# A change to a kernel

A Trainium2 kernel in raw Bass. Each change is traced through the code before it is run; then its result is given, and at the end why.

## The inputs

From the reference program:

~~~python
kernel_name = 'mk_macaron_d2_jaxref_r8_463be0'
~~~

The reference program's inputs, by name, type and shape:

~~~text
L0_attn_x: float32 [1, 1024, 512]
L0_attn_bv_q: float32 [4, 128]
L0_attn_bv_k: float32 [4, 128]
L0_attn_bv_v: float32 [4, 128]
L0_ffn_Wq: float32 [64, 512]
L0_ffn_Wr: float32 [48, 64]
L0_ffn_aux_keys: float32 [128, 64]
L0_ffn_aux_values: float32 [128, 512]
L0_ffn_Wvd: float32 [32, 512]
L0_ffn_Wvu: float32 [512, 32]
L0_ffn_Wu1: float32 [128, 512]
L0_ffn_bu1: float32 [128]
L0_ffn_Wu2: float32 [1, 128]
L0_ffn_bu2: float32 [1]
L0_ffn_gate_w1: float32 []
L0_ffn_gate_bias: float32 []
L0_ffn_log_rel: float32 [128]
L1_attn_wq: float32 [512, 512]
L1_attn_wk: float32 [512, 512]
L1_attn_wv: float32 [512, 512]
L1_attn_wo: float32 [512, 512]
L1_ffn_gate_w: float32 [8, 512]
L1_ffn_w1: float32 [8, 800, 512]
L1_ffn_w2: float32 [8, 512, 800]
L1_ffn_w3: float32 [8, 800, 512]
~~~

## The kernel

This version passes the check below. Parts that the changes do not touch are left out, as marked.

~~~python
from contextlib import ExitStack
import numpy as np
import concourse.bass as bass
from concourse import mybir
ALU = mybir.AluOpType
ACT = mybir.ActivationFunctionType
AX = mybir.AxisListType
F32 = mybir.dt.float32
BF16 = mybir.dt.bfloat16
U32 = mybir.dt.uint32
P = 128
T, D = 1024, 512
NT = T // P
C = D // P
HT_ = T // 2
BOT, RDIM, NSLOT, VB = 64, 48, 128, 32
NH0 = 4
NH1, HD1 = 32, 16
GH = 4
NG = NH1 // GH
SLOTS = 6
KS = SLOTS * HD1
VC = HD1 + 1
HP = HD1 // 2
QRING = 4
NE, FF, TOPK = 8, 800, 2
SR = 32
NSTR = P // SR
NSTEP = -(-((T * TOPK + NE * (SR - 1)) // SR) // NSTR)
NBLK = NSTEP * NSTR
FH = FF // 2
# ... lines 32 to 35 left out
HOLE = -3.0e38
PSUM_F = 512
def macaron_program(nc, A, out, stages=6):
    ctx = ExitStack()
    with ctx:
        def sb(name, shape, dt=F32):
            return ctx.enter_context(nc.sbuf_tensor(name, shape, dt))
        def sem(name):
            return ctx.enter_context(nc.semaphore(name))
        X = sb("X", [P, NT, D])
        HH = sb("HH", [P, NT * D + C * T])
        H = HH[:, 0:NT * D].rearrange("p (i d) -> p i d", i=NT)
        HT = HH[:, NT * D:NT * D + C * T].rearrange("p (c t) -> p c t", c=C)
        ident = sb("ident", [P, P])
        identb = sb("identb", [P, P], BF16)
        mask_ts = sb("mask_ts", [P, P], BF16)
        mask_st = sb("mask_st", [P, P], BF16)
        tri = sb("tri", [P, P])
        ones = sb("ones", [P, P])
# ... lines 55 to 61 stand in the diff
        STAT = sb("STAT", [P, NT, 6])
        MV = sb("MV", [P, NT, 2])
        RS = sb("RS", [P, NT])
        VE = sb("VE", [P, NT])
        MH = sb("MH", [P, NT])
# ... lines 67 to 69 left out
        wqT = sb("wqT", [P, C, BOT])
        wu1T = sb("wu1T", [P, C, P])
        wu2T = sb("wu2T", [P, 1])
        LR = sb("LR", [P, NSLOT])
        MK = sb("MK", [BOT, 2 * NSLOT])
# ... lines 75 to 81 stand in the diff
            at = [0]
            def take(shape, dt=F32, parts=P):
                n = int(np.prod(shape))
                words = n if dt in (F32, U32) else (n + 1) // 2
                ap = arena[0:parts, at[0]:at[0] + words]
                at[0] += words
                assert at[0] <= ARENA_F, at[0]
# ... lines 89 to 96 left out
        PS = ctx.enter_context(nc.psum_tensor("PS", [P, 8, PSUM_F], F32))
        s_const = sem("s_const")
# ... lines 99 to 104 left out
        s_ht = sem("s_ht")
        c_dve, c_act, c_pool = sem("c_dve"), sem("c_act"), sem("c_pool")
        sems = {}
        def S(name):
            if name not in sems:
                sems[name] = sem(name)
            return sems[name]
        counts = {"dve": 0, "act": 0, "pool": 0}
        def chain(eng, key, s):
            def link(ins):
                counts[key] += 1
                ins.then_inc(s, 1)
                eng.wait_ge(s, counts[key])
                return ins
            return link
        def end_stage(eng, k, engines=4):
# ... lines 121 to 124 left out
        valuesT = take([C, NSLOT])
        wvdT = take([C, VB])
        wvuT = take([D], parts=VB)
# ... lines 128 to 138 left out
        ROTD = take([2 * NT, P])
        ROTR = arena[0:1, 13000:13000 + 2 * T]
        take = carve()
        XH = take([NT, D])
        qT = take([T], parts=BOT)
        gT = take([T])
        SCR = take([NT, NSLOT])
        ATT = take([NT, NSLOT])
        REP = take([NT, NSLOT])
        EW = take([NT, NSLOT])
# ... lines 149 to 155 left out
        HST = take([C, T])
# ... lines 157 to 159 left out
        XB = take([2, D])
        XBT = take([2, C, P])
        AC = take([FF])
        ACT_T = take([2, FC, P])
        ACT_R = take([2, SR])
        YB = take([2, D])
        W2B = take([D])
        W2_LAST = take([FC // 2, D])
        W13, W2A = [None] * NSTR, [None] * NSTR
        for j in (2, 0, 1):
            held = take([2 * C * FF + FC * D])
            W13[j] = held[:, 0:2 * C * FF].rearrange("p (a m c f) -> p a m c f", a=2, m=2, c=2)
            W2A[j] = [held[:, 2 * C * FF:2 * C * FF + FC * D].rearrange("p (c d) -> p c d", d=D)]
            if j == 0:
# ... lines 174 to 194 stand in the diff
                names = "abcdefg"[:len(shape)]
                ap = ap.rearrange(f"p ({' '.join(names)}) -> p {' '.join(names)}",
# ... lines 197 to 230 stand in the diff
        CS = take([2, T])
        MST = take([T], BF16)
        MP = take([2, GH, NT])
        NM = take([NT, GH])
        M3 = take([NT, GH, 3], BF16)
        REC = take([4 * GH])
        QT = take([QRING, GH, T], BF16)
        KT = take([QRING, GH, T], BF16)
        WQKV = take([3, C, D])
# ... lines 240 to 245 left out
        WO = CS.rearrange("p n t -> p (n t)").rearrange("p (c d) -> p c d", c=C)
        OT = HT[:, 0, :].rearrange("p (a t) -> p a t", a=2)
        MASKW = U[:].bitcast(BF16)
        OTM = H
        OTT = HT
# ... lines 251 to 253 left out
        def cols(J, i):
            return max(J * HT_, i * P), (J + 1) * HT_
        STEPS0 = [(h, J, i) for h in range(NH0) for J in range(2) for i in range(4 * J + 4)]
        SMALL_LOADS = [
# ... lines 258 to 279 stand in the diff
            link(eng.tensor_scalar(b_alpha, b_alpha, 1.0 / P, None, ALU.mult))
            link(eng.tensor_scalar(b_abs, binds, 0.0, 2.0, ALU.is_ge, ALU.mult))
            link(eng.tensor_scalar(b_abs, b_abs, 1.0, None, ALU.subtract))
            for n in range(3):
                link(eng.scalar_tensor_tensor(b_hard[:, n, :], b_abs[:, n, :], b_alpha[:, n:n + 1], binds[:, n, :],
                                              ALU.mult, ALU.subtract))
            link(eng.tensor_tensor(b_hard, b_hard, binds, ALU.add))
            eng.tensor_tensor(b_qk, b_hard[:, 0, :], b_hard[:, 1, :], ALU.mult).then_inc(S("s_binds"), 1)
# ... lines 288 to 294 left out
            eng.tensor_copy(QKB[:], PS[:, 4, 0:NH0])
            link(eng.tensor_copy(VBR[:], PS[:, 5, :]))
# ... lines 297 to 302 stand in the diff
            for n, rows in ((0, cosv), (1, sinv)):
                for i in range(NT):
# ... lines 305 to 311 stand in the diff
            eng.iota(by_stream[:], [[SR * NSTEP, NSTR - 1]], base=SR * NSTEP, channel_multiplier=0,
                     allow_small_or_imprecise_dtypes=True).then_inc(S("s_iota"), 1)
        def pe_init(eng):
            eng.wait_ge(s_const, N_CONST)
            for c in range(C):
                mm = eng.matmul(PS[0:VB, 0, 0:NSLOT], wvdT[:, c, :], valuesT[:, c, :], start=(c == 0), stop=(c == C - 1))
            mm.then_inc(S("s_pre1"), 1)
            eng.matmul(PS[0:RDIM, 2, 0:NSLOT], wrT, keysT, start=True, stop=True).then_inc(S("s_pre1"), 1)
            eng.wait_ge(S("s_pre1c"), 1)
            eng.matmul(PS[:, 1, :], a1, wvuT, start=True, stop=True).then_inc(S("s_pre2"), 1)
            eng.matmul(PS[0:BOT, 3, 0:NSLOT], wr, rk, start=True, stop=True).then_inc(S("s_pre2"), 1)
            eng.wait_ge(S("s_binds"), 1)
            eng.transpose(PS[:, 4, 0:NH0], b_qk, ident[0:NH0, 0:NH0]).then_inc(S("s_pre2"), 1)
            for h in range(NH0):
                mm = eng.matmul(PS[:, 5, h * P:(h + 1) * P], headsel[:, h, :], b_hard[:, 2, :], start=True, stop=True)
            mm.then_inc(S("s_pre2"), 1)
# ... lines 328 to 332 left out
            for i in range(NT):
                mm = eng.matmul(PS[0:1, i // 4, (i % 4) * P:(i % 4 + 1) * P], ones[:, 0:1], ROTD[:, NT + i, :],
# ... lines 335 to 337 left out
        def dve_front(eng, link, k):
            if k == 0:
                eng.wait_ge(s_xin, 16 * NT)
            for J in range(2):
                for i in range(4 * J, 4 * J + 4):
                    ins = eng.bn_stats(STAT[:, i, :], X[:, i, :])
# ... lines 344 to 513 left out
        def dve_attn0(eng, link, k):
# ... lines 515 to 518 left out
            for h in range(NH0):
                for J in range(2):
# ... lines 521 to 529 left out
                    ins = eng.tensor_tensor(xs, xs, OV0[:, g % 2, :].rearrange("p (a d) -> p a d", a=4), ALU.add)
            link(ins)
        xg_in = [sem("xg_in0"), sem("xg_in1")]
# ... lines 533 to 540 left out
        def up_in(eng, j, a, e, cond=None):
# ... lines 542 to 544 left out
        def down_in(eng, j, e, cond=None):
            at = 0
# ... lines 547 to 552 left out
        def tail_in(eng, j, e, cond=None):
# ... lines 554 to 560 left out
            down_in(eng, j, guess(j))
        def sp_moe(eng, k, f):
# ... lines 563 to 569 stand in the diff
                eng.wait_ge(s_h, NT * k + i + 1)
                eng.dma_start(HD[i * P:(i + 1) * P, :], H[:, i, :]).then_inc(S("s_hd"), 16)
# ... lines 572 to 578 stand in the diff
            late = None
            for p in range(NSTEP + 1):
                if p < NSTEP:
# ... lines 582 to 588 stand in the diff
                            eng.wait_ge(w13_in[a], N13 * (LOADS * f + 1))
                        elif a == 0:
# ... lines 591 to 593 left out
                        for j in range(NSTR):
# ... lines 595 to 608 left out
        def rows_back(eng, i, j):
            eng.dma_start(YT[:, i, j, :], YS[1 + j * T + i * P:1 + j * T + (i + 1) * P, :]).then_inc(yl_in[i], 16)
# ... lines 611 to 624 stand in the diff
                eng.wait_ge(S("m_yc"), NSTEP * f + p + 1)
# ... lines 626 to 653 stand in the diff
                    for c in range(C):
                        if hf == 0 and c % 2 == 0:
                            eng.wait_ge(w13_in[c // 2], N13 * (LOADS * f + p + 2))
                        for m in range(2):
                            for j in range(NSTR):
                                mm = eng.matmul(PS[SR * j:SR * j + SR, 2 * hf + m, 0:FH],
# ... lines 660 to 662 left out
                        if hf == 1 and c == 1:
                            mm.then_inc(S("m_wf"), 1)
                    mm.then_inc(S("m_h"), 1)
            def down(p):
                G, u = NSTEP * f + p, p % 2
                eng.wait_ge(w2_in, N2 * (LOADS * f + p + 2))
                eng.wait_ge(S("m_at"), G + 1)
                if G >= 2:
                    eng.wait_ge(S("m_yc"), G - 1)
# ... lines 672 to 676 left out
                for j in range(NSTR):
                    mm = eng.matmul(PS[SR * j:SR * j + SR, 4 + u, :], ACT_R[SR * j:SR * j + SR, u, :],
                                    W2B[SR * j:SR * j + SR, :], start=False, stop=True, skip_group_check=True)
                mm.then_inc(S("m_y"), 1)
            for p in range(NSTEP):
                up(p)
                if p >= 1:
# ... lines 684 to 691 stand in the diff
                    for hf in range(2):
                        eng.wait_ge(S("m_h"), 2 * G + hf + 1)
                        if G > 0:
                            eng.wait_ge(S("m_at"), G)
                        eng.activation(AC[:, hf * FH:(hf + 1) * FH], PS[:, 2 * hf, 0:FH], ACT.Silu).then_inc(S("m_sg"), 1)
                if p >= 1:
                    u = (p - 1) % 2
                    eng.wait_ge(S("m_y"), G)
                    if p >= 3 or f == 1:
                        eng.wait_ge(y_out[u], 16 * (NSTEP // 2 * f + (p - 1) // 2))
                    eng.copy(YB[:, u, :], PS[:, 4 + u, :]).then_inc(S("m_yc"), 1)
            for u in range(2):
                eng.wait_ge(y_out[u], 8 * NSTEP * (f + 1))
# ... lines 705 to 749 stand in the diff
            shape = [P, NT * TOPK, NSTR - 1]
# ... lines 751 to 786 stand in the diff
                if G >= 2:
                    eng.wait_ge(S("m_h"), 2 * G - 2)
                for a in range(NSTR):
                    for b in range(NSTR):
                        src = XB[SR * a:SR * a + SR, u, :].rearrange("p (c f) -> p c f", c=C)
                        tr = eng.transpose(XBT[SR * b:SR * b + SR, u, :, SR * a:SR * a + SR], src[:, :, SR * b:SR * b + SR])
                tr.then_inc(S("m_xt"), 1)
            def product(G, hf):
# ... lines 795 to 801 stand in the diff
                if p + 1 < NSTEP:
                    turn_rows(p + 1)
                product(G, 1)
                eng.wait_ge(S("m_act"), 2 * G + 2)
                if G >= 2:
                    eng.wait_ge(S("m_y"), G - 1)
                for a in range(NSTR):
                    rows = slice(SR * a, SR * a + SR)
                    eng.transpose(ACT_R[rows, u, :], AC[rows, FC * P:FF])
                    for b in range(NSTR):
                        src = AC[rows, 0:FC * P].rearrange("p (c f) -> p c f", c=FC)
                        tr = eng.transpose(ACT_T[SR * b:SR * b + SR, u, :, rows], src[:, :, SR * b:SR * b + SR])
                tr.then_inc(S("m_at"), 1)
            for i in range(NT):
                eng.wait_ge(yl_in[i], 16 * TOPK * (f + 1))
# ... lines 817 to 903 left out
        def restack(eng, x, g):
            dst, slots = ((QT, QSLOT), (KT, KSLOT))[x]
            for s in range(SLOTS):
                rows = SPD[x][g // 4].rearrange("(a r) (f h) t -> a (r f) h t", r=2, f=HP)
                eng.dma_start(dst[s * HD1:(s + 1) * HD1, g % QRING],
                              rows[slots[s], :, (g % 4) * GH:(g % 4 + 1) * GH]).then_inc(S(f"s_ld{g % QRING}"), 16)
        def sp_attn1(eng, k):
            eng.wait_ge(stage_end, 4 * k)
            eng.wait_ge(S("s_csd"), 16)
            for n in (1, 0, 2):
# ... lines 914 to 919 stand in the diff
                    x, half, J = qk_of(QK_AT[r])
                    eng.wait_ge(S("s_p3"), r + 1)
                    for a in range(SLOTS):
                        eng.dma_start(SPD[x][half, a, :, J * HT_:(J + 1) * HT_].rearrange("(f h) t -> h f t", f=HP),
                                      PARTS[:, r % 2, a]).then_inc(S(f"s_pw{r % 2}"), 16)
                elif u[0] == "ld":
# ... lines 926 to 929 left out
                    if g >= QRING:
                        eng.wait_ge(S("s_av"), 12 * (g - QRING + 1))
# ... lines 932 to 934 left out
                    if g == QRING:
                        eng.wait_ge(S("s_rope"), len(QK_AT))
                        eng.dma_start(WO, A["wo"]).then_inc(S("s_wo"), 16)
                elif u[0] == "mtr":
                    g = u[1]
                    eng.wait_ge(S("s_md"), RING_AT[u] + 1)
                    if g >= QRING:
                        eng.wait_ge(S("s_av"), 12 * (g - QRING + 1))
                    for h in range(GH):
                        eng.dma_start(QT[KS:KS + 3, g % QRING, h, :], MST[3 * h:3 * h + 3, :]).then_inc(S("s_mr"), 16)
            eng.wait_ge(S("s_av"), 12 * NG)
            for j in range(3):
                guess_in(eng, 1, j)
# ... lines 948 to 955 stand in the diff
                eng.tensor_tensor(RO[:, r % 2, 1, :], RO[:, r % 2, 1, :], TR[:, 1, :], ALU.add).then_inc(S("s_radd"), 1)
        def pe_attn1(eng, k):
            eng.wait_ge(S("s_wqkv"), 48)
            eng.wait_ge(s_ht, NT * k + NT)
            for u, n in numbered():
# ... lines 961 to 963 left out
                if kind == "pm":
                    w, j = u[1:]
                    at = 4 + 2 * (w % 2)
# ... lines 967 to 970 left out
                    if WORK[w][0] == "qk":
# ... lines 972 to 974 left out
                        mm = eng.matmul(PS[:, at + par, :], wcols[:, par], HT[:, c, J * HT_:(J + 1) * HT_],
                                        start=(c == 0), stop=(c == C - 1))
                        last = j == 2 * C - 1
                    else:
                        i = WORK[w][1]
                        mm = eng.matmul(PS[:, at, :], HT[:, j, i * P:(i + 1) * P], WQKV[:, 2, j, :],
                                        start=(j == 0), stop=(j == C - 1))
                        last = j == C - 1
                    if last:
                        mm.then_inc(S("s_proj"), 1)
                elif kind == "max":
                    g, h, i = u[1:]
                    slot, b, wide = g % QRING, ring(u), (i + 1) * P
                    if h == 0 and i == 0:
                        eng.wait_ge(S(f"s_ld{slot}"), 16 * 2 * SLOTS * (g // QRING + 1))
                    for lo in range(0, wide, HT_):
                        hi = min(lo + HT_, wide)
                        mm = eng.matmul(PS[:, b + lo // HT_, 0:hi - lo], QT[0:KS, slot, h, i * P:(i + 1) * P],
                                        KT[0:KS, slot, h, lo:hi], start=True, stop=True)
                    mm.then_inc(S("s_mf"), 1)
                elif kind == "mtr":
                    g = u[1]
                    eng.wait_ge(S("s_m3"), g + 1)
                    for i in range(NT):
                        tr = eng.transpose(PS[0:3 * GH, ring(u), :].bitcast(BF16)[:, i * P:(i + 1) * P],
                                           M3[:, i].rearrange("p h k -> p (h k)"), identb[:])
                    tr.then_inc(S("s_mf"), 1)
                elif kind == "exp":
                    g, J, i, h = u[1:]
# ... lines 1004 to 1010 stand in the diff
                        eng.wait_ge(S("s_mr"), 16 * GH * (g + 1))
                    if n >= 3:
# ... lines 1013 to 1015 left out
                    mm = eng.matmul(bank[:, 0:hi - lo], KT[0:KS + 3, slot, h, i * P:(i + 1) * P],
                                    QT[0:KS + 3, slot, h, lo:hi], start=True, stop=not diag, skip_group_check=True)
                    if diag:
                        mm = eng.matmul(bank[:, 0:P], identb[:], mask_st[:], start=False, stop=True,
                                        skip_group_check=True)
                    mm.then_inc(S("s_st"), 1)
                elif kind == "av":
                    g, J, i = u[1:]
                    lo, hi = cols(J, i)
                    eng.wait_ge(S("s_p"), GH * (n + 1))
                    if i == 0 and 2 * g + J > 0:
                        eng.wait_ge(S("s_oc"), 2 * g + J)
                    for h in range(GH):
                        mm = eng.matmul(PS[32 * h:32 * h + 32, 7, lo - J * HT_:HT_],
# ... lines 1030 to 1033 left out
                elif kind == "turn":
                    g, J = u[1:]
                    eng.wait_ge(S("s_oc"), 2 * g + J + 1)
                    for j in range(4):
                        tr = eng.transpose(PS[:, ring(u), j * P:(j + 1) * P], OT[:, J, j * P:(j + 1) * P], ident[:])
# ... lines 1039 to 1057 left out
        def act_attn1(eng, link, k):
            for u, n in numbered():
# ... lines 1060 to 1082 left out
                elif kind == "exp":
# ... lines 1084 to 1088 left out
                    if n >= 3 * GH:
                        eng.wait_ge(S("s_av"), n // GH - 2)
                    eng.activation(PB[:, (n // GH) % 3, h, 0:hi - lo], PS[:, 4 + n % 3, 0:hi - lo], ACT.Exp,
                                   scale=SCALE1).then_inc(S("s_p"), 1)
                elif kind == "oc":
# ... lines 1094 to 1097 left out
                    eng.copy(OT[:, J, :], PS[:, 7, :]).then_inc(S("s_oc"), 1)
            for i in range(NT):
                eng.wait_ge(S("s_ottr"), i + 1)
                eng.copy(OTT[:, :, i * P:(i + 1) * P],
                         PS[:, i % 2, :].rearrange("p (c t) -> p c t", c=C)).then_inc(S("s_ott"), 1)
# ... lines 1103 to 1108 stand in the diff
                if kind == "rope":
                    r = u[1]
                    w = QK_AT[r]
                    J = qk_of(w)[2]
                    t = slice(J * HT_, (J + 1) * HT_)
# ... lines 1114 to 1122 left out
                    eng.tensor_tensor(TR[:, 1, :], even, CS[:, 1, t], ALU.mult).then_inc(S("s_rope"), 1)
# ... lines 1124 to 1128 left out
                elif kind == "p3":
                    r = u[1]
                    eng.wait_ge(S("s_p2"), r + 1)
                    eng.tensor_tensor(PARTS[:, r % 2, 4:6, :], RO[:, r % 2], PARTS[:, r % 2, 2:4, :],
                                      ALU.subtract).then_inc(S("s_p3"), 1)
# ... lines 1134 to 1140 left out
                elif kind == "shift":
                    g = u[1]
                    eng.wait_ge(S("s_md"), RING_AT[("max", g, GH - 1, NT - 1)] + 1)
                    link(eng.tensor_scalar(NM, MP[:, g % 2].rearrange("p h a -> p a h"), -1.0, None, ALU.mult))
                    link(eng.tensor_copy(M3[:, :, :, 0], NM))
                    link(eng.tensor_tensor(NM, NM, M3[:, :, :, 0], ALU.subtract))
                    link(eng.tensor_copy(M3[:, :, :, 1], NM))
                    eng.tensor_tensor(M3[:, :, :, 2], NM, M3[:, :, :, 1], ALU.subtract).then_inc(S("s_m3"), 1)
                elif kind == "mtr":
                    g = u[1]
# ... lines 1151 to 1156 stand in the diff
                    eng.wait_ge(S("s_mf"), RING_AT[u] + 1)
                    o = PS[:, ring(u), :].rearrange("p (a h c) -> p a h c", a=4, h=GH)
                    rec = REC.rearrange("p (a h) -> p a h", a=4)
                    if 2 * g + J > 0:
                        eng.wait_ge(S("s_md"), RING_AT[("turn", g, 0) if J else ("turn", g - 1, 1)] + 1)
                    link(eng.reciprocal(rec, o[:, :, :, HD1]))
                    eng.tensor_tensor(OTM[:, 4 * J:4 * J + 4, g * GH * HD1:(g + 1) * GH * HD1].rearrange(
                        "p a (h d) -> p a h d", h=GH), o[:, :, :, 0:HD1],
                        rec.unsqueeze(3).broadcast_to([P, 4, GH, HD1]), ALU.mult).then_inc(S("s_md"), 1)
            for i in range(NT):
                eng.wait_ge(S("s_wop"), i + 1)
                eng.tensor_tensor(X[:, i, :], X[:, i, :], PS[:, 4 + i % 4, :], ALU.add).then_inc(S("s_x1"), 1)
# ... lines 1169 to 1172 left out
        def _(sp):
# ... lines 1174 to 1184 left out
        def _(pool):
# ... lines 1186 to 1291 left out
~~~

## The check

Each version is built for the chip and then run in the instruction-level simulator with its race detector on. The run must end, and the outputs must be finite and agree with the reference within bounds. A version can fail by a data race, a semaphore race, a deadlock, NaN or inf, wrong values, a read of memory that it has not written, or a refusal by the build. The simulator fills memory that was never written with NaN and refuses most reads of bytes that still belong to an earlier tile.

## Change 1, to the kernel above

~~~diff
--- before.py
+++ after.py
@@ -55,7 +55,15 @@
         meanw = sb("meanw", [P, P])
         small = sb("small", [P, 64])
         iota = sb("iota", [P, P])
-        token = sb("token", [P, NT, TOPK])
+        iotab = sb("iotab", [P, P], BF16)
+        trib = sb("trib", [P, P], BF16)
+        onesb = sb("onesb", [P, P], BF16)
+        tile_of = sb("tile_of", [P, NT, TOPK], BF16)
+        row_of = sb("row_of", [P, 1])
+        block_of = sb("block_of", [P, 2])
+        starts = sb("starts", [P, NSTR])
+        goes_on = sb("goes_on", [P, 1])
+        guessed = sb("guessed", [P, 1])
         spare = sb("spare", [P, NSTEP])
         by_row = sb("by_row", [P, T // SR])
         by_stream = sb("by_stream", [P, NSTR - 1])
@@ -75,7 +83,7 @@
         U = sb("U", [NSLOT, D])
         QKB = sb("QKB", [P, NH0])
         VBR = sb("VBR", [P, D])
-        gateT = sb("gateT", [P, C, NE])
+        gateT = sb("gateT", [P, C, SR])
         ARENA_F = 36000
         arena = sb("arena", [P, ARENA_F])
         def carve():
@@ -174,21 +182,22 @@
                 YT = held[:, 0:TOPK * NT * D].rearrange("p (a b d) -> p a b d", a=NT, b=TOPK)
         W13[3] = HH[:, 0:2 * C * FF].rearrange("p (a m c f) -> p a m c f", a=2, m=2, c=2)
         W2A[3] = [HH[:, 2 * C * FF:2 * C * FF + FC // 2 * D].rearrange("p (c d) -> p c d", d=D), W2_LAST]
-        LGT = XB.rearrange("p u d -> p (u d)")[0:NE]
-        EBC = XBT.rearrange("p u c t -> p (u c t)")[0:1, 0:NBLK * NE].rearrange("p (b e) -> p b e", e=NE)
-        yb = YB.rearrange("p u d -> p (u d)")
-        blk_iota = yb[0:1, 0:NBLK * NE].rearrange("p (b e) -> p b e", e=NE)
-        OHH = yb[:, NBLK * NE:NBLK * NE + NT * TOPK * NSTEP].rearrange("p (a b) -> p a b", b=NSTEP)
-        GE = XBT.rearrange("p u c t -> p (u c t)")[:, NBLK * NE:NBLK * NE + NT * TOPK * (NSTEP + 1)].rearrange(
-            "p (a b) -> p a b", b=NSTEP + 1)
-        OHL = arena[:, 2 * D + 2 * C * P:2 * D + 2 * C * P + NT * TOPK * P].rearrange("p (a b) -> p a b", b=P)
-        RT = sb("RT", [P, 1600])
+        LGT = XB.rearrange("p u d -> p (u d)")
+        xbt = XBT.rearrange("p u c t -> p (u c t)").bitcast(BF16)
+        GE = xbt[:, 0:NT * TOPK * (NSTEP + 1)].rearrange("p (a b) -> p a b", b=NSTEP + 1)
+        at = 2 * D + 2 * C * P
+        OHL = arena[:, at:at + NT * TOPK * P // 2].bitcast(BF16).rearrange("p (a b) -> p a b", b=P)
+        yb = YB.rearrange("p u d -> p (u d)").bitcast(BF16)
+        EQ = yb[:, 0:NT * TOPK * NSTEP].rearrange("p (a b) -> p a b", b=NSTEP)
+        OHH = yb[:, NT * TOPK * NSTEP:3 * NT * TOPK * NSTEP].rearrange("p (a n b) -> p a n b", n=2, b=NSTEP)
+        RT = sb("RT", [P, 1160])
         rt = [0]
         def rtake(shape, dt=F32, parts=P):
             n = int(np.prod(shape))
-            ap = RT[0:parts, rt[0]:rt[0] + n]
-            rt[0] += n
-            assert rt[0] <= 1600
+            words = n if dt in (F32, U32) else (n + 1) // 2
+            ap = RT[0:parts, rt[0]:rt[0] + words]
+            rt[0] += words
+            assert rt[0] <= 1160
             if dt != F32:
                 ap = ap.bitcast(dt)
             if len(shape) > 1:
@@ -197,34 +206,34 @@
                                   **{k: v for k, v in zip(names, shape)})
             return ap
         LG = rtake([NT, NE])
-        PR = rtake([NT, NE])
-        LMX = rtake([NT])
-        LSM = rtake([NT])
         V8 = rtake([NT, 8])
         I8 = rtake([NT, 8], U32)
-        IF = rtake([NT, 2])
         WT = rtake([NT, 2])
-        WS = rtake([NT])
+        FALL = rtake([NT])
+        LESS = rtake([NT])
+        DEN = rtake([NT])
         OH = rtake([NT, 2, NE])
-        MM = rtake([NT, NE])
-        OFF = rtake([NT + 1, NE])
+        MM = rtake([NT + 1, NE], BF16)
         NB32 = rtake([NE, T // SR])
-        BB = rtake([NE + 1])
         NBK = rtake([NE])
+        BB = rtake([NE])
+        BASE = rtake([NE])
         POSE = rtake([NT, NE])
         POSK = rtake([NT, 2, NE])
         POSF = rtake([NT, 2])
-        LOW, STREAM, STEP = (rtake([NT * TOPK]) for _ in range(3))
+        STREAM, ROW, STEP = (rtake([NT * TOPK]) for _ in range(3))
+        LOW = rtake([NT * TOPK], BF16)
         CUTS = rtake([NT * TOPK, NSTR - 1])
-        SLOT = rtake([NSTEP])
+        FOUND = rtake([3, NSTEP])
         HOLES = rtake([NSTEP])
         FROM = rtake([NSTEP])
-        TOP = rtake([NSTEP])
+        TO = rtake([NSTEP])
         GIDX = rtake([NSTEP], U32)
         SIDX = rtake([NSTEP], U32)
-        EBF = rtake([NBLK], parts=1)
-        EBP = rtake([NBLK], parts=1)
-        EBX = rtake([NBLK], U32, parts=1)
+        EBC = rtake([2, NE])
+        EBF = rtake([2])
+        EBP = rtake([2])
+        EBX = rtake([1], U32)
         HD = nc.dram_tensor("h_scratch", [T, D], F32, kind="Internal").ap()
         YS = nc.dram_tensor("y_scratch", [1 + TOPK * T + NBLK * SR, D], F32, kind="Internal").ap()
         take = carve()
@@ -258,22 +267,27 @@
             (ident, "ident"), (identb, "identb"), (mask_ts, "mask_ts"), (mask_st, "mask_st"),
             (tri, "tri"), (small, "small"), (headsel, "headsel"),
             (wqT, "ffn_wqT"), (wu1T, "ffn_wu1T"), (wu2T, "ffn_wu2T"), (LR, "ffn_lr"),
-            (gateT, "gateT"), (valuesT, "valuesT"), (wvdT, "wvdT"), (wvuT, "wvuT"),
+            (valuesT, "valuesT"), (wvdT, "wvdT"), (wvuT, "wvuT"),
             (wrT, "wrT"), (wr, "wr"), (keysT, "keysT"), (binds, "binds"),
         ]
         def sp_init(eng):
             for i in range(NT):
                 eng.dma_start(X[:, i, :], A["x"][i * P:(i + 1) * P, :]).then_inc(s_xin, 16)
+            eng.wait_ge(S("s_gate0"), 1)
+            eng.dma_start(gateT[:, :, 0:NE], A["gateT"]).then_inc(s_const, 16)
             for dst, name in SMALL_LOADS:
                 eng.dma_start(dst if isinstance(dst, bass.AP) else dst[:], A[name]).then_inc(s_const, 16)
             eng.wait_ge(S("s_rotr"), 1)
             eng.dma_start(CSD, ROTR).then_inc(S("s_csd"), 16)
             guess_in(eng, 0, 0)
             guess_in(eng, 0, 1)
-        N_CONST = 16 * len(SMALL_LOADS)
+        N_CONST = 16 * (len(SMALL_LOADS) + 1)
         def dve_init(eng, link):
             eng.memset(ones[:], 1.0)
+            eng.memset(gateT[:], 0.0).then_inc(S("s_gate0"), 1)
             eng.memset(meanw[:], 1.0 / T)
+            eng.memset(MM[:, NT, :], 0.0)
+            eng.memset(onesb[:], 1.0)
             eng.wait_ge(s_const, N_CONST)
             link(eng.scalar_tensor_tensor(b_abs, binds, -1.0, binds, ALU.mult, ALU.max))
             link(eng.tensor_reduce(b_alpha, b_abs, AX.X, ALU.add))
@@ -297,6 +311,14 @@
             eng.wait_ge(S("s_rotp"), 1)
             eng.tensor_copy(ROTR[:, 0:T].rearrange("p (a t) -> p a t", a=2), PS[0:1, 6:8, :])
             eng.tensor_copy(ROTR[:, T:2 * T].rearrange("p (a t) -> p a t", a=2), PS[0:1, 0:2, :]).then_inc(S("s_rotr"), 1)
+            eng.tensor_copy(trib[:], tri[:])
+            eng.wait_ge(S("s_iota"), 1)
+            eng.tensor_copy(iotab[:], iota[:])
+            link(eng.tensor_scalar(starts[:], iota[:, 0:NSTR * NSTEP:NSTEP], block_of[:, 0:1], None, ALU.is_equal))
+            link(eng.tensor_reduce(goes_on[:], starts[:], AX.X, ALU.add))
+            link(eng.tensor_scalar(goes_on[:], goes_on[:], -1.0, 1.0, ALU.mult, ALU.add))
+            link(eng.tensor_tensor(starts[:], starts[:], iota[:, 0:2 * NSTR:2], ALU.mult))
+            eng.tensor_reduce(guessed[:], starts[:], AX.X, ALU.add)
             eng.drain().then_inc(S("s_init"), 1)
         def pool_init(eng):
             eng.wait_ge(s_const, N_CONST)
@@ -305,7 +327,9 @@
                     ins = eng.tensor_scalar(ROTD[:, NT * n + i, :], ident[:], rows[:, i:i + 1], None, ALU.mult)
             ins.then_inc(S("s_rotd"), 1)
             eng.iota(iota[:], [[1, P]], base=0, channel_multiplier=0, allow_small_or_imprecise_dtypes=True)
-            eng.iota(token[:], [[P, NT], [T, TOPK]], base=1, channel_multiplier=1, allow_small_or_imprecise_dtypes=True)
+            eng.iota(tile_of[:], [[1, NT], [0, TOPK]], base=0, channel_multiplier=0, allow_small_or_imprecise_dtypes=True)
+            eng.iota(row_of[:], [[1, 1]], base=1, channel_multiplier=1, allow_small_or_imprecise_dtypes=True)
+            eng.iota(block_of[:], [[-1, 2]], base=0, channel_multiplier=1, allow_small_or_imprecise_dtypes=True)
             eng.iota(spare[:], [[P, NSTEP]], base=1 + TOPK * T, channel_multiplier=1,
                      allow_small_or_imprecise_dtypes=True)
             eng.iota(by_row[:], [[SR, T // SR]], base=0, channel_multiplier=0, allow_small_or_imprecise_dtypes=True)
@@ -563,7 +587,6 @@
             eng.wait_ge(stage_end, 4 * k)
             if f == 0:
                 guess_in(eng, f, 2)
-            eng.dma_start(blk_iota, A["blk_iota"]).then_inc(S("s_blk"), 16)
             for j in range(NSTR):
                 tail_in(eng, j, guess(j))
             for i in range(NT):
@@ -572,7 +595,7 @@
             eng.wait_ge(S("s_hd"), 16 * NT * (f + 1))
             eng.wait_ge(s_tr, NT * k + NT)
             up_in(eng, 3, 0, guess(3))
-            eng.wait_ge(S("s_lgt"), 2 * f + 2)
+            eng.wait_ge(S("s_lgt"), 4 * f + 4)
             up_in(eng, 3, 1, guess(3))
             down_in(eng, 3, guess(3))
             eng.wait_ge(S("s_eb"), f + 1)
@@ -582,7 +605,7 @@
                     now = []
                     for j in range(NSTR):
                         q = j * NSTEP + p
-                        x = eng.value_load(EBX[0:1, q:q + 1], min_val=0, max_val=2 * NE - 1)
+                        x = eng.value_load(EBX[q:q + 1, 0:1], min_val=0, max_val=2 * NE - 1)
                         now.append((bass.ds(x % NE, 1), x >= NE))
                     for a in range(2):
                         if p == 0:
@@ -611,14 +634,17 @@
         def pool_moe(eng, link, k, f):
             def gather(p):
                 u = p % 2
-                if p >= 2 or f == 1:
-                    eng.wait_ge(S("m_xt"), NSTEP * f + p - 1)
+                if p == 2:
+                    eng.wait_ge(S("s_x0"), f + 1)
+                elif p > 2 or f == 1:
+                    eng.wait_ge(S("m_xt"), (NSTEP - 1) * f + max(p - 2, 0))
                 eng.indirect_dma_start(XB[:, u, :], None, HD[:, :],
                                        bass.IndirectOffsetOnAxis(ap=GIDX[:, p:p + 1], axis=0)).then_inc(xg_in[u], 16)
             eng.wait_ge(S("s_idx"), f + 1)
             eng.wait_ge(S("s_hd"), 16 * NT * (f + 1))
             gather(0)
             gather(1)
+            eng.wait_ge(S("s_sidx"), f + 1)
             for p in range(NSTEP):
                 if p + 2 < NSTEP:
                     gather(p + 2)
@@ -626,28 +652,51 @@
                 eng.indirect_dma_start(YS[:, :], bass.IndirectOffsetOnAxis(ap=SIDX[:, p:p + 1], axis=0),
                                        YB[:, p % 2, :], None).then_inc(y_out[p % 2], 16)
         def pe_moe(eng, k, f):
-            for J in range(2):
-                eng.wait_ge(s_ht, NT * k + 4 * J + 4)
+            def logits(q):
+                eng.wait_ge(s_ht, NT * k + 2 * q + 2)
                 for c in range(C):
-                    mm = eng.matmul(PS[0:NE, 2 + J, :], gateT[:, c, :], HT[:, c, J * HT_:(J + 1) * HT_],
-                                    start=(c == 0), stop=(c == C - 1))
+                    mm = eng.matmul(PS[SR * c:SR * c + SR, 2 + q // 2, q % 2 * 256:q % 2 * 256 + 256], gateT[:, c, :],
+                                    HT[:, c, 2 * q * P:(2 * q + 2) * P], start=True, stop=True, skip_group_check=True)
                 mm.then_inc(S("s_lgt"), 1)
-            eng.wait_ge(S("s_lgtc"), 2 * f + 2)
-            for i in range(NT):
-                tr = eng.transpose(PS[:, 4, i * NE:(i + 1) * NE], LGT[:, i * P:(i + 1) * P], ident[0:NE, 0:NE])
-            tr.then_inc(S("s_lg"), 1)
+            def turn_logits(q):
+                eng.wait_ge(S("s_lgtc"), 4 * f + q + 1)
+                for i in (2 * q, 2 * q + 1):
+                    tr = eng.transpose(PS[:, 4 + i // 4, i % 4 * P:(i % 4 + 1) * P], LGT[:, i * P:(i + 1) * P], ident[:])
+                tr.then_inc(S("s_lg"), 1)
+            logits(0)
+            logits(1)
+            turn_logits(0)
+            logits(2)
+            turn_logits(1)
+            logits(3)
+            turn_logits(2)
+            turn_logits(3)
             eng.wait_ge(S("s_mm"), f + 1)
-            mmv = MM.rearrange("p a b -> p (a b)")
-            eng.matmul(PS[:, 5, 0:NT * NE], tri[:], mmv, start=True, stop=True)
-            eng.matmul(PS[:, 6, 0:NT * NE], ones[:], mmv, start=True, stop=True).then_inc(S("s_rank"), 1)
+            ranks = PS[:, 6, 0:(NT + 1) * NE].rearrange("p (a e) -> p a e", e=NE)
+            eng.matmul(ranks, trib[:], MM, start=True, stop=False, skip_group_check=True)
+            for i in range(NT):
+                mm = eng.matmul(ranks[:, i + 1:NT + 1], onesb[:], MM[:, i:i + 1, :].broadcast_to([P, NT - i, NE]),
+                                start=False, stop=(i == NT - 1), skip_group_check=True)
+            mm.then_inc(S("s_rank"), 1)
             eng.wait_ge(S("s_low"), f + 1)
+            last = NT * TOPK - 1
             for m in range(NT * TOPK):
-                mm = eng.matmul(PS[:, 7, 0:NSTEP], OHL[:, m, :], OHH[:, m, :], start=(m == 0), stop=(m == NT * TOPK - 1))
+                mm = eng.matmul(PS[:, 7, 0:2 * NSTEP], OHL[:, m, :], OHH[:, m].rearrange("p n b -> p (n b)"),
+                                start=(m == 0), stop=(m == last), skip_group_check=True)
+                if m % TOPK == 1:
+                    mm = eng.matmul(PS[:, 7, 2 * NSTEP:3 * NSTEP], OHL[:, m, :], EQ[:, m, :],
+                                    start=(m == 1), stop=(m == last), skip_group_check=True)
             mm.then_inc(S("s_inv"), 1)
-            eng.wait_ge(S("s_idx"), f + 1)
+            eng.wait_ge(xg_in[0], 16 * (NSTEP // 2 * f + 1))
+            for c in range(C):
+                tr = eng.transpose(PS[:, 6, c * P:(c + 1) * P], XB[:, 0, c * P:(c + 1) * P], ident[:])
+            tr.then_inc(S("s_x0"), 1)
             def up(p):
                 G, u = NSTEP * f + p, p % 2
-                eng.wait_ge(S("m_xt"), G + 1)
+                if p == 0:
+                    eng.wait_ge(S("m_x0"), f + 1)
+                else:
+                    eng.wait_ge(S("m_xt"), (NSTEP - 1) * f + p)
                 for hf in range(2):
                     if G > 0:
                         eng.wait_ge(S("m_act"), 2 * G - 1 + hf)
@@ -684,8 +733,10 @@
                     down(p - 1)
             down(NSTEP - 1)
         def act_moe(eng, link, k, f):
-            eng.wait_ge(S("s_lmx"), f + 1)
-            eng.activation(PR, LG, ACT.Exp).then_inc(S("s_pr"), 1)
+            eng.wait_ge(S("s_fall"), f + 1)
+            eng.activation(LESS, FALL, ACT.Exp).then_inc(S("s_less"), 1)
+            eng.wait_ge(S("s_x0"), f + 1)
+            eng.copy(XBT[:, 0], PS[:, 6, :].rearrange("p (c t) -> p c t", c=C)).then_inc(S("m_x0"), 1)
             for p in range(NSTEP + 1):
                 G = NSTEP * f + p
                 if p < NSTEP:
@@ -705,45 +756,39 @@
             for i in range(NT):
                 rows_back(eng, i, 1)
         def dve_moe(eng, link, k, f):
-            for J in range(2):
-                eng.wait_ge(S("s_lgt"), 2 * f + J + 1)
-                eng.tensor_copy(LGT[:, J * HT_:(J + 1) * HT_], PS[0:NE, 2 + J, :]).then_inc(S("s_lgtc"), 1)
-            eng.wait_ge(S("s_lg"), f + 1)
-            lg = PS[:, 4, 0:NT * NE].rearrange("p (a b) -> p a b", a=NT)
-            link(eng.tensor_reduce(LMX, lg, AX.X, ALU.max))
-            eng.tensor_tensor(LG, lg, LMX.unsqueeze(2).broadcast_to([P, NT, NE]), ALU.subtract).then_inc(S("s_lmx"), 1)
-            eng.wait_ge(S("s_pr"), f + 1)
-            link(eng.tensor_reduce(LSM, PR, AX.X, ALU.add))
-            link(eng.reciprocal(LSM, LSM))
-            link(eng.tensor_tensor(PR, PR, LSM.unsqueeze(2).broadcast_to([P, NT, NE]), ALU.mult))
-            for i in range(NT):
-                ins = eng.max(V8[:, i, :], PR[:, i, :])
-            link(ins)
-            for i in range(NT):
-                ins = eng.max_index(I8[:, i, :], V8[:, i, :], PR[:, i, :])
-            link(eng.tensor_tensor(WS, V8[:, :, 0], V8[:, :, 1], ALU.add))
-            link(eng.reciprocal(WS, WS))
-            link(eng.tensor_tensor(WT, V8[:, :, 0:TOPK], WS.unsqueeze(2).broadcast_to([P, NT, TOPK]), ALU.mult))
-            link(eng.tensor_scalar(WT, WT, 0.5, None, ALU.mult))
-            link(eng.tensor_copy(IF, I8[:, :, 0:TOPK]))
+            def logits_out(q):
+                eng.wait_ge(S("s_lgt"), 4 * f + q + 1)
+                eng.tensor_copy(LGT[:, 2 * q * P:(2 * q + 2) * P],
+                                PS[:, 2 + q // 2, q % 2 * 256:q % 2 * 256 + 256]).then_inc(S("s_lgtc"), 1)
+            def top_two(J):
+                eng.wait_ge(S("s_lg"), 4 * f + 2 * J + 2)
+                four = PS[:, 4 + J, :].rearrange("p (a j e) -> p a e j", a=4, j=NSTR)[:, :, 0:NE, :]
+                link(eng.tensor_reduce(LG[:, 4 * J:4 * J + 4, :], four, AX.X, ALU.add))
+                for i in range(4 * J, 4 * J + 4):
+                    ins = eng.max(V8[:, i, :], LG[:, i, :])
+                link(ins)
+                for i in range(4 * J, 4 * J + 4):
+                    ins = eng.max_index(I8[:, i, :], V8[:, i, :], LG[:, i, :])
+                link(ins)
+            logits_out(0)
+            logits_out(1)
+            logits_out(2)
+            top_two(0)
+            logits_out(3)
+            top_two(1)
             four = [P, NT, TOPK, NE]
             link(eng.tensor_tensor(OH, iota8.unsqueeze(1).unsqueeze(1).broadcast_to(four),
-                                   IF.unsqueeze(3).broadcast_to(four), ALU.is_equal))
-            eng.tensor_tensor(MM, OH[:, :, 0, :], OH[:, :, 1, :], ALU.add).then_inc(S("s_mm"), 1)
-            link(eng.memset(OFF[:, 0, :], 0.0))
-            link(eng.memset(BB[:, 0:1], 0.0))
+                                   I8[:, :, 0:TOPK].unsqueeze(3).broadcast_to(four), ALU.is_equal))
+            eng.tensor_tensor(MM[:, 0:NT, :], OH[:, :, 0, :], OH[:, :, 1, :], ALU.add).then_inc(S("s_mm"), 1)
             eng.wait_ge(S("s_rank"), f + 1)
-            for i in range(NT):
-                link(eng.tensor_tensor(OFF[:, i + 1, :], OFF[:, i, :], PS[:, 6, i * NE:(i + 1) * NE], ALU.add))
             many = [P, NE, T // SR]
-            link(eng.tensor_tensor(NB32, OFF[:, NT, :].unsqueeze(2).broadcast_to(many),
+            link(eng.tensor_tensor(NB32, PS[:, 6, NT * NE:(NT + 1) * NE].unsqueeze(2).broadcast_to(many),
                                    by_row[:].unsqueeze(1).broadcast_to(many), ALU.is_gt))
             link(eng.tensor_reduce(NBK, NB32, AX.X, ALU.add))
-            for e in range(NE):
-                link(eng.tensor_tensor(BB[:, e + 1:e + 2], BB[:, e:e + 1], NBK[:, e:e + 1], ALU.add))
-            link(eng.tensor_scalar(NBK, BB[:, 0:NE], float(SR), None, ALU.mult))
-            link(eng.tensor_tensor(POSE, PS[:, 5, 0:NT * NE].rearrange("p (a b) -> p a b", a=NT), OFF[:, 0:NT, :], ALU.add))
-            link(eng.tensor_tensor(POSE, POSE, NBK.unsqueeze(1).broadcast_to([P, NT, NE]), ALU.add))
+            link(eng.tensor_tensor_scan(BB, ones[:, 0:NE], NBK, 0.0, ALU.mult, ALU.add))
+            link(eng.tensor_tensor(BASE, BB, NBK, ALU.subtract))
+            link(eng.scalar_tensor_tensor(POSE, BASE.unsqueeze(1).broadcast_to([P, NT, NE]), float(SR),
+                                          PS[:, 6, 0:NT * NE].rearrange("p (a b) -> p a b", a=NT), ALU.mult, ALU.add))
             link(eng.tensor_tensor(POSK, OH, POSE.unsqueeze(2).broadcast_to(four), ALU.mult))
             link(eng.tensor_reduce(POSF, POSK, AX.X, ALU.add))
             pos = POSF.rearrange("p a b -> p (a b)")
@@ -751,36 +796,42 @@
             link(eng.tensor_tensor(CUTS, pos.unsqueeze(2).broadcast_to(shape),
                                    by_stream[:].unsqueeze(1).broadcast_to(shape), ALU.is_ge))
             link(eng.tensor_reduce(STREAM, CUTS, AX.X, ALU.add))
-            link(eng.scalar_tensor_tensor(LOW, STREAM, -float(SR * NSTEP), pos, ALU.mult, ALU.add))
+            link(eng.scalar_tensor_tensor(ROW, STREAM, -float(SR * NSTEP), pos, ALU.mult, ALU.add))
             high = [P, NT * TOPK, NSTEP + 1]
-            link(eng.tensor_tensor(GE, LOW.unsqueeze(2).broadcast_to(high),
+            link(eng.tensor_tensor(GE, ROW.unsqueeze(2).broadcast_to(high),
                                    by_row[:, 0:NSTEP + 1].unsqueeze(1).broadcast_to(high), ALU.is_ge))
             link(eng.tensor_reduce(STEP, GE[:, :, 1:NSTEP], AX.X, ALU.add))
             link(eng.tensor_tensor(STEP, STREAM, STEP, ALU.subtract))
-            link(eng.scalar_tensor_tensor(LOW, STEP, float(SR), LOW, ALU.mult, ALU.add))
+            link(eng.scalar_tensor_tensor(LOW, STEP, float(SR), ROW, ALU.mult, ALU.add))
             low = [P, NT * TOPK, P]
-            eng.tensor_tensor(OHL, iota[:].unsqueeze(1).broadcast_to(low), LOW.unsqueeze(2).broadcast_to(low), ALU.is_equal)
+            eng.tensor_tensor(OHL, iotab[:].unsqueeze(1).broadcast_to(low), LOW.unsqueeze(2).broadcast_to(low), ALU.is_equal)
             high = [P, NT * TOPK, NSTEP]
-            link(eng.tensor_tensor(OHH, GE[:, :, 0:NSTEP], GE[:, :, 1:NSTEP + 1], ALU.subtract))
-            eng.tensor_tensor(OHH, OHH, token[:].rearrange("p a b -> p (a b)").unsqueeze(2).broadcast_to(high),
-                              ALU.mult).then_inc(S("s_low"), 1)
-            ebs = [1, NBLK, NE]
-            eng.wait_ge(S("s_blk"), 16 * (f + 1))
-            link(eng.tensor_tensor(EBC, blk_iota, BB[0:1, 1:NE + 1].unsqueeze(1).broadcast_to(ebs), ALU.is_ge))
+            link(eng.tensor_tensor(EQ, GE[:, :, 0:NSTEP], GE[:, :, 1:NSTEP + 1], ALU.subtract))
+            eng.tensor_tensor(OHH[:, :, 0, :], EQ, tile_of[:].rearrange("p a b -> p (a b)").unsqueeze(2).broadcast_to(high),
+                              ALU.mult)
+            eng.tensor_scalar(OHH[:, :, 1, :], EQ, row_of[:], None, ALU.mult).then_inc(S("s_low"), 1)
+            pair = [P, 2, NE]
+            link(eng.tensor_tensor(EBC, block_of[:].unsqueeze(2).broadcast_to(pair),
+                                   BB.unsqueeze(1).broadcast_to(pair), ALU.is_ge))
             link(eng.tensor_reduce(EBF, EBC, AX.X, ALU.add))
             link(eng.tensor_scalar(EBF, EBF, NE - 1.0, None, ALU.min))
-            link(eng.tensor_copy(EBP[:, 1:NBLK], EBF[:, 0:NBLK - 1]))
-            link(eng.tensor_copy(EBP.rearrange("p (a b) -> p a b", b=NSTEP)[:, :, 0], blk_iota[:, 0:2 * NSTR:2, 0]))
-            link(eng.tensor_tensor(EBP, EBF, EBP, ALU.not_equal))
-            eng.scalar_tensor_tensor(EBX, EBP, float(NE), EBF, ALU.mult, ALU.add).then_inc(S("s_eb"), 1)
+            link(eng.tensor_scalar(EBP[:, 0:1], EBF[:, 1:2], goes_on[:], guessed[:], ALU.mult, ALU.add))
+            link(eng.tensor_tensor(EBP[:, 1:2], EBF[:, 0:1], EBP[:, 0:1], ALU.not_equal))
+            eng.scalar_tensor_tensor(EBX, EBP[:, 1:2], float(NE), EBF[:, 0:1], ALU.mult, ALU.add).then_inc(S("s_eb"), 1)
+            eng.tensor_tensor(FALL, V8[:, :, 1], V8[:, :, 0], ALU.subtract).then_inc(S("s_fall"), 1)
             eng.wait_ge(S("s_inv"), f + 1)
-            link(eng.tensor_copy(SLOT, PS[:, 7, 0:NSTEP]))
-            link(eng.tensor_scalar(HOLES, SLOT, 0.0, None, ALU.is_equal))
+            link(eng.tensor_copy(FOUND, PS[:, 7, 0:3 * NSTEP].rearrange("p (a b) -> p a b", a=3)))
+            link(eng.scalar_tensor_tensor(FROM, FOUND[:, 0, :], float(P), FOUND[:, 1, :], ALU.mult, ALU.add))
+            eng.tensor_scalar(GIDX, FROM, 1.0, 1.0, ALU.max, ALU.subtract).then_inc(S("s_idx"), 1)
+            link(eng.tensor_scalar(HOLES, FOUND[:, 1, :], 0.0, None, ALU.is_equal))
+            link(eng.scalar_tensor_tensor(TO, FOUND[:, 2, :], float(T), FROM, ALU.mult, ALU.add))
             link(eng.tensor_tensor(HOLES, HOLES, spare[:], ALU.mult))
-            eng.tensor_tensor(SIDX, HOLES, SLOT, ALU.add)
-            link(eng.tensor_scalar(FROM, SLOT, 1.0, 1.0, ALU.max, ALU.subtract))
-            link(eng.tensor_scalar(TOP, SLOT, 1.0 + T, -float(T), ALU.is_ge, ALU.mult))
-            eng.tensor_tensor(GIDX, FROM, TOP, ALU.add).then_inc(S("s_idx"), 1)
+            eng.tensor_tensor(SIDX, HOLES, TO, ALU.add).then_inc(S("s_sidx"), 1)
+            eng.wait_ge(S("s_less"), f + 1)
+            link(eng.tensor_scalar(DEN, LESS, 1.0, None, ALU.add))
+            link(eng.reciprocal(DEN, DEN))
+            link(eng.tensor_scalar(WT[:, :, 0], DEN, 0.5, None, ALU.mult))
+            link(eng.tensor_tensor(WT[:, :, 1], WT[:, :, 0], LESS, ALU.mult))
             def turn_rows(p):
                 G, u = NSTEP * f + p, p % 2
                 eng.wait_ge(xg_in[u], 16 * (NSTEP // 2 * f + p // 2 + 1))
@@ -795,7 +846,6 @@
                 eng.wait_ge(S("m_sg"), 2 * G + hf + 1)
                 half = AC[:, hf * FH:(hf + 1) * FH]
                 eng.tensor_tensor(half, half, PS[:, 2 * hf + 1, 0:FH], ALU.mult).then_inc(S("m_act"), 1)
-            turn_rows(0)
             for p in range(NSTEP):
                 G, u = NSTEP * f + p, p % 2
                 product(G, 0)
@@ -914,6 +964,9 @@
                 eng.dma_start(WQKV[:, n], A["wqkv"][:, n]).then_inc(S("s_wqkv"), 16)
                 if n == 1:
                     eng.dma_start(CS.rearrange("p n t -> p (n t)"), CSD.broadcast_to([P, 2 * T])).then_inc(S("s_cs"), 16)
+            eng.wait_ge(S("s_one3"), 1)
+            eng.dma_start(KT[KS:KS + 3].rearrange("p r h t -> p (r h) t"),
+                          MST[0:3].unsqueeze(1).broadcast_to([3, QRING * GH, T])).then_inc(S("s_kones"), 16)
             for u, n in numbered():
                 if u[0] == "sw":
                     r = u[1]
@@ -948,8 +1001,6 @@
         def pool_attn1(eng, link, k):
             eng.memset(VA, 1.0).then_inc(S("s_va1"), 1)
             eng.wait_ge(S("s_va1"), 1)
-            eng.memset(KT[KS:KS + 3], 1.0).then_inc(S("s_kones"), 1)
-            eng.wait_ge(S("s_kones"), 1)
             for r in range(len(QK_AT)):
                 eng.wait_ge(S("s_rope"), r + 1)
                 eng.tensor_tensor(RO[:, r % 2, 0, :], RO[:, r % 2, 0, :], TR[:, 0, :], ALU.subtract)
@@ -1004,7 +1055,7 @@
                     slot = g % QRING
                     lo, hi = cols(J, i)
                     if n == 0:
-                        eng.wait_ge(S("s_kones"), 1)
+                        eng.wait_ge(S("s_kones"), 16)
                         eng.wait_ge(S("s_rope"), len(QK_AT))
                         eng.wait_ge(S("s_vc"), NT)
                     if J == 0 and i == 0 and h == 0:
@@ -1103,6 +1154,7 @@
         def dve_attn1(eng, link, k):
             eng.memset(MASKW[:, 0:T - P], 0.0)
             link(eng.tensor_copy(MASKW[:, T - P:T], mask_ts[:]))
+            eng.memset(MST[0:3], 1.0).then_inc(S("s_one3"), 1)
             eng.wait_ge(S("s_cs"), 16)
             for u, n in numbered():
                 kind = u[0]
@@ -1151,6 +1203,8 @@
                     eng.wait_ge(S("s_mf"), RING_AT[u] + 1)
                     if g >= 1:
                         eng.wait_ge(S("s_mr"), 16 * GH * g)
+                    else:
+                        eng.wait_ge(S("s_kones"), 16)
                     eng.tensor_copy(MST[0:3 * GH, :], PS[0:3 * GH, ring(u), :].bitcast(BF16)).then_inc(S("s_md"), 1)
                 elif kind == "turn":
                     g, J = u[1:]
~~~

### Trace

1. Hunks in order.
   - Constants: `token` goes. `iotab`, `trib`, `onesb`, `tile_of`, `row_of`, `block_of`, `starts`, `goes_on` and `guessed` arrive. `gateT` widens to SR columns.
   - Overlays: LGT takes all 128 partitions; GE, OHL, EQ and OHH become bf16 over XBT, AC/ACT_T and YB. RT shrinks to 1160 words.
   - Loads: `gateT` is loaded after `s_gate0`. DVE init and Pool init gain lines.
   - sp_moe: the `blk_iota` load goes, `s_lgt` counts to 4 per pass, EBX is read by partition.
   - pool_moe: `s_x0`, new `m_xt` counts, `s_sidx`.
   - pe_moe: quadrant logits in banks 2 and 3, turns in banks 4 and 5, ranks in bank 6, inverse in bank 7 columns 0:54, row turn in bank 6.
   - act_moe: Exp of FALL, copy to XBT slot 0.
   - dve_moe: routing rewritten, `turn_rows(0)` removed.
   - attn1: KT's ones rows come by DMA from MST, `s_kones` reaches 16.

2. Constants by hand. T*TOPK + 8*31 = 2296, and 2296//32 = 71, so NSTEP = 18 and NBLK = 72. `iota[:, 0:72:18]` gives 0, 18, 36, 54, four columns as in `starts`. A partition whose block starts a stream gets goes_on = 0 and guessed = 0, 2, 4 or 6; the others get goes_on = 1 and guessed = 0. That reproduces the removed previous-expert logic, and EBX is partition q, as `EBX[q:q+1, 0:1]` reads it.

3. `gateT`: could the load race with the zero fill? `eng.wait_ge(S("s_gate0"), 1)` precedes the DMA, and N_CONST counts the extra 16. PE waits on N_CONST before use. The padded columns 8:32 stay zero. Ordered.

4. RT words: LG 64, V8 64, I8 64, WT 16, FALL/LESS/DEN 24, OH 128, MM 36, NB32 256, NBK/BB/BASE 24, POSE 64, POSK 128, POSF 16, STREAM/ROW/STEP 48, LOW 8, CUTS 48, FOUND 54, five NSTEP arrays 90, EBC 16, EBF/EBP/EBX 5. The sum is 1153, below 1160.

5. Logits: each c writes its own quadrant with start=True. q=1 starts again in bank 2 and clears bits there, but nothing accumulates on q=0's columns, so its data stay. `top_two` sums the four quadrants after the transpose. PE writes bank 2 for q=1 while DVE may copy q=0 from that bank: `logits(1)` is issued without waiting for `s_lgtc`. DVE's `logits_out(0)` waits only for `s_lgt` 4f+1, then reads bank 2 columns 0:256 as PE writes columns 256:512. The Trainium skill says that any two engines in one bank and quadrant at once collide, even at disjoint columns. No printed wait separates this pair, so a bank conflict is a real candidate on the chip. The removed code had one bank per J. The same question stands for `logits(3)`: it follows `turn_logits(1)`, which waits `s_lgtc` 4f+2, while DVE may be in `logits_out(2)` on bank 3. Likewise `turn_logits(3)` against bank 5 has no reader yet, since `top_two(1)` waits 4f+4.

6. Does the check see step 5's pair? The accesses touch different bytes. The check lists a data race through its detector, and whether that detector works by bank or by bytes is not printed. The passing code has similar neighbours: in `av`, the oc copy is fenced by `s_oc`. This stays a possible failure.

7. Ranks: one start=True over 72 columns of bank 6, then start=False on subranges. `tri` and `ones` sums are at most 1024 in fp32, with exact bf16 inputs of 0 or 1. Column NT of MM is zero from init. The result is the `tri` sums plus earlier tiles, and column NT the total. Sound.

8. The inverse product in bank 7, trip by trip. At m=0, `start=(m == 0)` clears the bank's bits and writes columns 0:36. At m=1 the first matmul, start False, adds into 0:36. Then the EQ matmul has `start=(m == 1)`, True, on columns 36:54. Does that start touch columns 0:36? The Trainium skill's PSUM page states that a first matmul clears the bits of the whole 2 KiB bank over the quadrants written. All 128 partitions are written, so the bits of 0:36 clear too. At m=2 the matmul on 0:36 finds clear bits and overwrites: the sums of m=0 and m=1 are lost. From m=2 to m=15 it accumulates. Columns 36:54 keep m=1, 3, ..., 15.

9. Consequence. m=0 and m=1 are tile 0, tokens 0 to 127, both choices. Their slots have FOUND[1] = 0, so HOLES is 1. For a first choice SIDX is a spare row. For a second choice FOUND[2] = 1 survives, so `TO` = 1024 and SIDX = spare + 1024 = 3073 + 128p + partition. YS has 1 + 2048 + 2304 = 4353 rows, so the last legal index is 4352; p ≥ 10 goes past it.

10. Does such a p occur? Tile 0's tokens come first in each expert's range. With about 8 to 9 blocks per expert, experts start near blocks 0, 9, 17, 26, 34, 43, 51, 60, and modulo 18 several of these are 15 to 17. So with ordinary routing the scatter writes outside YS. Even without that, YS rows 1..128 and 1025..1152 are never written by the scatter, and `rows_back` reads them as NaN.

11. Remaining waits. `m_xt` now counts 17 per pass: gather p=3 waits 17f+1, after turn_rows(1), and `up(p)` waits 17f+p; both match. Gather 2 waits `s_x0`, after PE read XB slot 0. XBT slot 0 is filled by ACT after `s_x0`, which PE issues after the inverse product, so GE is done. OHL over AC and OHH over YB are read by PE before `up(0)`, and ACT writes them only later.

12. Attention: MST[0:3] is filled before `s_one3`, the DMA waits for that, and the first `mtr` copy waits for `s_kones` 16. PE waits 16 also. Ordered.

13. Weighing. Step 8 is certain on every schedule given the bank-wide clearing. Its first visible effect is the out-of-bounds scatter at a late step, ahead of the NaN that the unwritten YS rows would bring. The bank sharing of step 5 is possible and depends on the detector. The forecast is a failure through an access out of bounds, with NaN as the next likeliest form.

Verdict before the run: it reads memory that it has not written, or goes out of bounds (chance of passing: 14 in 100).

### Result

The version failed with a data race.

~~~text
PsumBankConflict: PSUM bank conflict (core 0): DVE READ(PS) and the earlier PE WRITE(PS) both use PSUM bank 2, partitions 0-31, and nothing orders them: the earlier instruction is PE instruction #483 and engine DVE is only synchronized with PE instructions through #482.
Prior Instruction I-15403 :  PE Matmult wait:S[s_ht]>=28 out=[dt.float32@PS_set+1280:[[4096, 32], [1, 256]]] in=[dt.float32@HH_set+4352:[[8192, 128], [1, 256]], dt.float32@gateT_set:[[128, 128], [1, 32]]] start_tensor_calc=True stop_tensor_calc=True tile_size=(128, 32) tile_position=(0, 0) 
Current Instruction I-11912 : DVE TensorCopy wait:S[s_lgt]>=1 out=[dt.float32@arena_set:[[36000, 128], [1, 256]]] in=[dt.float32@PS_set+1024:[[4096, 128], [1, 256]]]  update:S[s_lgtc]++1
~~~

## Trying a fix

Step 5 names this pair: PE instruction #483 is `logits(1)`, `s_ht` 28, against `logits_out(0)`, `s_lgt` 1, in bank 2. Alternating banks 2 and 3 lets existing `s_lgtc` waits order every reuse. Step 8's lost sums remain; giving EQ bank 5 cures those.

~~~diff
--- before.py
+++ after.py
@@ -656,5 +656,5 @@
                 eng.wait_ge(s_ht, NT * k + 2 * q + 2)
                 for c in range(C):
-                    mm = eng.matmul(PS[SR * c:SR * c + SR, 2 + q // 2, q % 2 * 256:q % 2 * 256 + 256], gateT[:, c, :],
+                    mm = eng.matmul(PS[SR * c:SR * c + SR, 2 + q % 2, 0:256], gateT[:, c, :],
                                     HT[:, c, 2 * q * P:(2 * q + 2) * P], start=True, stop=True, skip_group_check=True)
                 mm.then_inc(S("s_lgt"), 1)
@@ -685,5 +685,5 @@
                                 start=(m == 0), stop=(m == last), skip_group_check=True)
                 if m % TOPK == 1:
-                    mm = eng.matmul(PS[:, 7, 2 * NSTEP:3 * NSTEP], OHL[:, m, :], EQ[:, m, :],
+                    mm = eng.matmul(PS[:, 5, 0:NSTEP], OHL[:, m, :], EQ[:, m, :],
                                     start=(m == 1), stop=(m == last), skip_group_check=True)
             mm.then_inc(S("s_inv"), 1)
@@ -760,5 +760,5 @@
                 eng.wait_ge(S("s_lgt"), 4 * f + q + 1)
                 eng.tensor_copy(LGT[:, 2 * q * P:(2 * q + 2) * P],
-                                PS[:, 2 + q // 2, q % 2 * 256:q % 2 * 256 + 256]).then_inc(S("s_lgtc"), 1)
+                                PS[:, 2 + q % 2, 0:256]).then_inc(S("s_lgtc"), 1)
             def top_two(J):
                 eng.wait_ge(S("s_lg"), 4 * f + 2 * J + 2)
@@ -821,5 +821,6 @@
             eng.tensor_tensor(FALL, V8[:, :, 1], V8[:, :, 0], ALU.subtract).then_inc(S("s_fall"), 1)
             eng.wait_ge(S("s_inv"), f + 1)
-            link(eng.tensor_copy(FOUND, PS[:, 7, 0:3 * NSTEP].rearrange("p (a b) -> p a b", a=3)))
+            eng.tensor_copy(FOUND[:, 0:2, :], PS[:, 7, 0:2 * NSTEP].rearrange("p (a b) -> p a b", a=2))
+            link(eng.tensor_copy(FOUND[:, 2, :], PS[:, 5, 0:NSTEP]))
             link(eng.scalar_tensor_tensor(FROM, FOUND[:, 0, :], float(P), FOUND[:, 1, :], ALU.mult, ALU.add))
             eng.tensor_scalar(GIDX, FROM, 1.0, 1.0, ALU.max, ALU.subtract).then_inc(S("s_idx"), 1)
~~~

`logits(2)` follows the `s_lgtc` wait of `turn_logits(0)`, and `logits(3)` that of `turn_logits(1)`, so each bank is drained before reuse. Bank 5 is free once `s_low` arrives, and `down(1)` reaches it only after DVE has read FOUND. Each inverse product then starts its own bank. The risks are a front-stage reader of bank 3 in left-out lines, now met two tiles earlier, and some further fault hidden behind the first. A pass is likelier than not. Chance of passing: 77 in 100.

The patched version failed with a data race.

~~~text
RaceCondition: Single-core race (core 0)
WRITE(arena) without proper synchronization with prior op WRITE(arena) that updates xg_in0 to 16, but this WRITE only waited on xg_in0 >= 0. Both are SDMA packets (numbered per (queue, engine) ring, over the whole run, in the order their producers registered them): prior is packets on SWDGE queue 0 (qPoolDynamic) engines 0,1,2,3,4,5,6,7,8,9,10,11,12,13,14,15 (#0 on engine 0); current is packets on SWDGE queue 0 (qPoolDynamic) engines 0,1,2,3,4,5,6,7,8,9,10,11,12,13,14,15 (#2 on engine 0): same ring (engine 0), but no packet from #0 up to (not including) #2 carries DMB or WB, and a bit on the l [cut]
[cut]
~~~

### A second try, on top of the first

The first fault is gone; another, which it hid, shows. By issue order, packets #0 and #2 are `gather(0)` and `gather(2)`, both writing XB slot 0. `gather(2)` waits only for `s_x0` at f + 1. PE raises that after waiting for `xg_in[0]` at 16, so Pool should inherit 16, yet the message grants it 0; its end is cut. `S(name)` returns an existing semaphore for a repeated name, and attention already counts `s_x1`. A left-out line likely raises `s_x0` in an earlier stage, so the wait passes at once, and ACT's copy is exposed too. The repair needs a private name at all three uses. A direct Pool wait on `xg_in[0]` supplies the order the message asks for, should that inference fail.

~~~diff
--- before.py
+++ after.py
@@ -636,5 +636,6 @@
                 u = p % 2
                 if p == 2:
-                    eng.wait_ge(S("s_x0"), f + 1)
+                    eng.wait_ge(xg_in[0], 16 * (NSTEP // 2 * f + 1))
+                    eng.wait_ge(S("m_x0_turned"), f + 1)
                 elif p > 2 or f == 1:
                     eng.wait_ge(S("m_xt"), (NSTEP - 1) * f + max(p - 2, 0))
@@ -691,5 +692,5 @@
             for c in range(C):
                 tr = eng.transpose(PS[:, 6, c * P:(c + 1) * P], XB[:, 0, c * P:(c + 1) * P], ident[:])
-            tr.then_inc(S("s_x0"), 1)
+            tr.then_inc(S("m_x0_turned"), 1)
             def up(p):
                 G, u = NSTEP * f + p, p % 2
@@ -736,5 +737,5 @@
             eng.wait_ge(S("s_fall"), f + 1)
             eng.activation(LESS, FALL, ACT.Exp).then_inc(S("s_less"), 1)
-            eng.wait_ge(S("s_x0"), f + 1)
+            eng.wait_ge(S("m_x0_turned"), f + 1)
             eng.copy(XBT[:, 0], PS[:, 6, :].rearrange("p (c t) -> p c t", c=C)).then_inc(S("m_x0"), 1)
             for p in range(NSTEP + 1):
~~~

Pool now waits for the first gather's full count and for PE's last read of XB slot 0, under a name that nothing printed shares, so `gather(2)` follows both. No cycle arises: PE needs only `gather(0)`, which is issued before that wait. One more semaphore may be allocated. The remaining risk is a further fault in later steps, the second pass or attention, none of which the failing runs are shown to have reached; a pass is still the likelier outcome. Chance of passing: 72 in 100.

The patched version passed the check.

The run confirms that the conflict and the race are gone together; no chip ran it. It does not show which of the rename and the direct wait cured the race: both tries guessed at left-out lines, over bank 3 and a shared `s_x0`. If the new name is unshared, the direct wait is redundant. EQ's own bank was never tested alone; it costs a second copy into FOUND. No printed overlap is lost, and the change's design stays.

## Why change 1 failed

The rule that decides the first fault is in the message and in the Trainium skill's PSUM page: two engines must not touch one bank and quadrant at once, even at disjoint columns. Before this change each J had its own bank. The page measured wrong data for colliding reads and status 1004, so a run on the chip can go wrong when the accesses overlap in time. No chip run is shown.

The second fault has a DMA rule: within one ring a later write is not ordered after an earlier write, and nothing is ordered across engines. Order can come here from the first gather's completion, directly or through an engine that waited for it. Before the change `gather(2)` waited for `m_xt`, which DVE raised in `turn_rows(0)` after its own `xg_in` wait. The runs show that order missing under `s_x0`; that the name is shared remains an inference.

The trace in hindsight. Step 5 found the exact pair and its missing wait. Step 6 then weakened it with "whether that detector works by bank or by bytes is not printed"; the message refused two accesses at different columns. Step 13 ranked the pair as only possible, although its lack of order holds on every schedule. It also put the scatter first, while `logits(1)` comes before the inverse product in `pe_moe`. Step 6's comparison with the `av` bank settled nothing about banks 2 and 3.

Step 11 accepted "Gather 2 waits `s_x0`, after PE read XB slot 0" from the printed lines. The second run showed that this wait did not order the two gathers. The trace did not ask whether a name passed to `S` was already in use. If it was, step 11's order for ACT's copy into XBT slot 0, which rests on the same wait, fails as well.

Step 8 agrees with the page's bank-wide clearing, but no run reported its effects in steps 9 and 10. The block positions in step 10 also assumed a routing that is not printed. The patched version removes this fault by giving EQ bank 5, so its start no longer clears the bits of columns 0:36 in bank 7.

To carry over. When a change splits a PSUM result into pieces copied out while PE writes the next piece, check every reader against the next writer by bank and quadrant rather than by columns. The same holds for any two of PE, ACT and DVE, reads and writes alike. Rank an unordered pair by where it comes in program order. When a wait uses a semaphore fetched by name, find every instruction that raises that name and check that the awaited count includes all of them that can land before the awaited one.
